# A change to a kernel

A Trainium2 kernel in raw Bass. Each change is traced through the code before it is run; then its result is given, and at the end why.

## The inputs

From the reference program:

~~~python
kernel_name = 'mk_xattn_seq_d2_seqx_r4_44d6f7'
~~~

The reference program's inputs, by name, type and shape:

~~~text
x: float32 [2, 512, 320]
ctx_768: float32 [2, 1024, 192]
L0_xattn_Wq: float32 [320, 320]
L0_xattn_Wk: float32 [192, 320]
L0_xattn_Wv: float32 [192, 320]
L0_xattn_Wq_ca: float32 [4, 320]
L0_xattn_Wk_ca: float32 [192, 320]
L0_xattn_Wv_ca: float32 [192, 320]
L0_xattn_Wout: float32 [320, 320]
L0_xattn_b_out: float32 [320]
L1_xattn_n1_g: float32 [320]
L1_xattn_n1_b: float32 [320]
L1_xattn_q1: float32 [320, 320]
L1_xattn_k1: float32 [320, 320]
L1_xattn_v1: float32 [320, 320]
L1_xattn_o1_w: float32 [320, 320]
L1_xattn_o1_b: float32 [320]
L1_xattn_n2_g: float32 [320]
L1_xattn_n2_b: float32 [320]
L1_xattn_q2: float32 [320, 320]
L1_xattn_k2: float32 [192, 320]
L1_xattn_v2: float32 [192, 320]
L1_xattn_o2_w: float32 [320, 320]
L1_xattn_o2_b: float32 [320]
L1_xattn_n3_g: float32 [320]
L1_xattn_n3_b: float32 [320]
L1_xattn_ff_w1: float32 [320, 2560]
L1_xattn_ff_b1: float32 [2560]
L1_xattn_ff_w2: float32 [1280, 320]
L1_xattn_ff_b2: float32 [320]
~~~

## The kernel

This version passes the check below. Parts that the changes do not touch are left out, as marked.

~~~python
import numpy as np
import concourse.bass as bass
from concourse import mybir
F32 = mybir.dt.float32
F32R = mybir.dt.float32r
ALU = mybir.AluOpType
ACT = mybir.ActivationFunctionType
AX = mybir.AxisListType
B, SQ, D = 2, 512, 320
SK, DC = 1024, 192
TOK = B * SQ
TT = TOK // 128
FTILES = [(0, 128), (128, 128), (256, 64)]
KF = len(FTILES)
CT, CP = 2, 96
NCA = 4
UQ = DC
H0, D0 = 8, 40
H1, D1 = 20, 16
# ... lines 20 to 24 left out
SLOTS = 4
SBANKS = (4, 5, 6)
W0, W1 = D0 + 2, D1 + 1
V0, V1 = H0 * W0 + 64 - W0, H1 * W1 + 32 - W1
OBANK = 7
class Attention:
    def __init__(self, name, heads, d, width, stack, nq, qt, keys, lead):
        self.name, self.heads, self.d = name, heads, d
        self.width = width
        self.g = 128 // width
        self.pairs = self.g // 2
        self.groups = B * heads // self.g
        self.stack, self.inner = stack, self.g // stack
        self.rows = 3 * d
        self.nq, self.qt, self.nqt = nq, qt, nq // qt
        self.keys = keys
        self.row = SK if keys > SQ else SQ
        self.kt = -(-keys // 128)
        self.size = [min(128, keys - 128 * t) for t in range(self.kt)]
        self.chunks = [(c, min(512, keys - c)) for c in range(0, keys, 512)]
        self.items = [(stack * i + e, q, c) for i in range(self.inner) for q in range(self.nqt)
                      for c in range(len(self.chunks)) for e in range(stack)]
        self.per_step = len(self.items) // self.kt
        self.lead = lead
        self.cols = self.g * self.nqt
        self.scale = float(d) ** -0.5
        assert len(self.items) % self.kt == 0
    def base(self, j):
        return 64 * (j % self.stack)
    def column(self, j, q):
# ... lines 55 to 61 stand in the diff
        self.a, self.n, self.number = a, n, number
        self.turn = number % SLOTS
class Stream:
    def __init__(self, name, attentions, number):
        self.name = name
        self.groups = []
        for a in attentions:
            for n in range(a.groups):
                self.groups.append(Group(a, n, number + len(self.groups)))
        self.steps = [(i, t) for i, g in enumerate(self.groups) for t in range(g.a.kt)]
        self.first_step, self.first_pair, pairs, k = {}, {}, 0, 0
        self.item_use, self.flip_use = {}, {}
        for s, (i, t) in enumerate(self.steps):
# ... lines 75 to 84 left out
        self.lead = self.groups[0].a.lead
    def pairs_to(self, i):
        return self.first_pair[i] + self.groups[i].a.kt * self.groups[i].a.pairs
    def chunks_at(self, s):
        reach = [s0 + self.groups[i].a.lead for s0, (i, t) in enumerate(self.steps[:s + 1])]
        before = max([self.lead - 1] + reach[:-1])
# ... lines 91 to 98 left out
S_FIRST = Stream("first", (A_MAIN, A_CA), 0)
S_SELF = Stream("self", (A_SELF,), 16)
S_CROSS = Stream("cross", (A_CROSS,), 26)
def build(nc, ins, out_dram):
    at = [16512]
    def place(name, shape, dt=F32, offset=None):
        size = int(np.prod(shape[1:])) * 4
        if offset is None:
            offset = at[0]
            at[0] += -(-size // 32) * 32
        return nc.alloc_sbuf_tensor_at(name, shape, dt, offset=offset)
    def region(size):
        start = at[0]
        at[0] += size
        return start
    ident = place("ident", [128, 128])
# ... lines 115 to 120 stand in the diff
    w_s2 = place("w_s2", [128, KF, D])
    w_pad_b = place("w_pad_b", [128, 5, D])
    w_pad_a = place("w_pad_a", [128, 5, D])
    act_high = place("act_high", [128, KF, TOK], F32R, offset=first_weight)
    act_low = place("act_low", [128, KF, TOK], F32R, offset=at[0])
# ... lines 126 to 141 stand in the diff
    probs = place("probs", [128, PRING, 2, SQ], F32, offset=r2 + 49152)
# ... lines 143 to 150 stand in the diff
    w2_raw = place("w2_raw", [128, FT, D], F32, offset=r1)
    w1_low = place("w1_low", [128, KF, 2 * FF], F32R, offset=r2)
    w1_high = place("w1_high", [128, KF, 2 * FF], F32R, offset=r2 + 30720)
    ff_low = place("ff_low", [128, FT, SQ], F32R, offset=r2 + 61440)
    ff_high = place("ff_high", [128, FT, SQ], F32R, offset=r2 + 81920)
    w2_low = place("w2_low", [128, FT, D], F32R, offset=r1)
    w2_high = place("w2_high", [128, FT, D], F32R, offset=r1 + 12800)
    gelu = place("gelu", [128, 2, SQ], F32, offset=r1 + 25600)
    split = place("split", [128, RING, 2, SQ], F32R, offset=r2 + 49152)
    ep3 = place("ep3", [32, B, SQ], offset=r2 + 65536)
    maxp = place("maxp", [128, SLOTS, 32])
    negm = place("negm", [128, SLOTS, 16])
    msplit = place("msplit", [16, SLOTS, 2, 128], F32R)
    r5 = region(2048)
    turned = place("turned", [128, SQ], offset=r5)
    recip = place("recip", [128, 32])
    ca_nat = place("ca_nat", [NCA, B, DC], offset=r5)
    r6 = region(3072)
    xhat = place("xhat", [128, 2, 384], offset=r6)
    wqca = place("wqca", [NCA, D], offset=r6)
    q2t = place("q2t", [128, KF, UQ], offset=r6)
    stats = place("stats", [128, 6])
    mv = place("mv", [128, TT, 2])
    rstd = place("rstd", [128, TT])
    std = place("std", [128, TT])
# ... lines 176 to 184 stand in the diff
        return nc.dram_tensor(name, shape, F32, kind="Internal").ap()
    q0_d, x0_d = dram("q0_d", [2, B * D, SQ]), dram("x0_d", [2, B * D, SQ])
    k0_d, cq_d = dram("k0_d", [2, B * D, SK]), dram("cq_d", [2, B * D, UQ])
    q1_d, k1_d = dram("q1_d", [2, B * D, SQ]), dram("k1_d", [2, B * D, SQ])
    q2_d, k2_d = dram("q2_d", [2, B * D, SQ]), dram("k2_d", [2, B * D, SK])
    count = [0]
    def sem(name):
        count[0] += 1
        return nc.alloc_semaphore(name)
    loads = {
        "a": [(act_t[:, :, 0:SQ], ins["x_t"][:, :, 0:SQ]), (w_s0[:], ins["Wq"])],
# ... lines 196 to 205 stand in the diff
    loaded_c, loaded_d = sem("loaded_c"), sem("loaded_d")
    ALL_A, ALL_B, ALL_C, ALL_D = (16 * len(loads[n]) for n in "abcd")
    def rows_of(dst, b, m, c, n):
        f0, fn = FTILES[m]
        return dst[:, b * D + f0:b * D + f0 + fn, c:c + n].rearrange("t f n -> f t n")
    def feat_job(w, parts, ktiles, src, m, b, c, n, dst):
        f0, fn = FTILES[m]
        return dict(kind="s", mm=[(w[0:p, k, f0:f0 + fn], src(k, p)) for k, p in zip(range(ktiles), parts)],
                    m=fn, n=n, src=None, dst=rows_of(dst, b, m, c, n))
    XP = [128, 128, 64]
    CPS = [CP, CP]
    def x_cols(b):
        return lambda k, p: act_t[0:p, k, b * SQ:(b + 1) * SQ]
    def c_cols(b, c):
        return lambda k, p: ctx_t[0:p, k, b * SK + c:b * SK + c + 512]
    def v_job(mm, layer, dst, tile):
        return dict(kind="v", mm=mm, layer=layer, src=None, dst=dst[:, tile, :])
    C_FROM = KF
    def q0_jobs(b):
        return [feat_job(w_s0, XP, KF, x_cols(b), m, b, 0, SQ, q0_d) for m in range(KF)]
    def key_jobs(w, dst, b):
        return [feat_job(w, CPS, CT, c_cols(b, c), m, b, c, 512, dst) for c in (0, 512) for m in range(KF)]
    def value_jobs(w, layer, dst, b):
        return [v_job([(ctx_t[0:CP, k, b * SK + t * 128:b * SK + t * 128 + 128], w[0:CP, k, :]) for k in range(CT)],
                      layer, dst, b * 8 + t) for t in range(8)]
# ... lines 231 to 244 stand in the diff
            for m in range(KF):
# ... lines 246 to 260 stand in the diff
        def __init__(self, name, jobs, banks=(0, 1, 2, 3), vbanks=(4, 5)):
            self.banks, self.vbanks = banks, vbanks
            self.jobs, ns, nv, nm = [], 0, 0, 0
            for at_, j in enumerate(jobs):
                j["at"] = at_
                if j["kind"] == "s":
                    j["i"], ns = ns, ns + 1
                    if j["mm"]:
                        nm += 1
                        j["mm_count"] = nm
                else:
                    j["i"], nv = nv, nv + 1
                    if j["mm"]:
                        nm += 1
                        j["mm_count"] = nm
                self.jobs.append(j)
# ... lines 277 to 282 stand in the diff
        def wait_stored(self, eng):
            for s in range(RING):
                n = len(range(s, self.ns, RING))
                if n:
                    eng.wait_ge(self.stored[s], 16 * n)
# ... lines 288 to 295 stand in the diff
        return ph.jobs[x * n // of:(x + 1) * n // of]
    def split_bank(ph, j):
        return PS[0:j["m"], ph.banks[j["i"] % len(ph.banks)], 0:j["n"]]
    def value_bank(ph, j):
        return PS[:, ph.vbanks[j["i"] % 2], 0:D]
# ... lines 301 to 305 left out
    def pe_projection(pe, ph, jobs=None):
        nb = len(ph.banks)
        for j in ph.jobs if jobs is None else jobs:
            inputs_in(pe, ph, j)
            if not j["mm"]:
                continue
            if j["kind"] == "s":
                if j["i"] >= nb:
                    pe.wait_ge(ph.low, j["i"] - nb + 1)
# ... lines 315 to 319 left out
            for k, (w, a) in enumerate(j["mm"]):
                mm = nc.tensor.matmul(o, w, a, start=(k == 0), stop=(k == len(j["mm"]) - 1))
            mm.then_inc(ph.product, 1)
    def heads_of(v, heads, w):
        return v[:, 0:heads * w].rearrange("p (h w) -> p h w", w=w)
    def act_projection(act, ph):
        for j in ph.jobs:
            inputs_in(act, ph, j)
            if j["mm"]:
                act.wait_ge(ph.product, j["mm_count"])
            i = j["i"]
            if j["kind"] == "s":
                if i >= RING:
                    act.wait_ge(ph.stored[i % RING], 16 * (i // RING))
                nc.scalar.copy(split[0:j["m"], i % RING, 0, 0:j["n"]],
                               split_bank(ph, j) if j["mm"] else j["src"]).then_inc(ph.high, 1)
            else:
                s = value_bank(ph, j)
                if j["layer"] == 0:
                    v, o = s.rearrange("p (h d) -> p h d", d=D0), heads_of(j["dst"], H0, W0)
                    nc.scalar.copy(o[:, :, 1:32], v[:, :, 0:31])
                    nc.scalar.copy(o[:, :, 33:42], v[:, :, 31:40]).then_inc(ph.padded, 1)
                else:
                    nc.scalar.copy(heads_of(j["dst"], H1, W1)[:, :, 1:W1],
                                   s.rearrange("p (h d) -> p h d", d=D1)).then_inc(ph.padded, 1)
    def dve_projection(dve, ph, jobs=None):
        for j in ph.jobs if jobs is None else jobs:
            if j["kind"] == "s":
                i = j["i"]
                dve.wait_ge(ph.high, i + 1)
                nc.vector.tensor_tensor(split[0:j["m"], i % RING, 1, 0:j["n"]],
                                        split_bank(ph, j) if j["mm"] else j["src"],
                                        split[0:j["m"], i % RING, 0, 0:j["n"]].bitcast(F32),
                                        ALU.subtract).then_inc(ph.low, 1)
    def sp_projection(sp, ph, jobs=None):
        for j in ph.jobs if jobs is None else jobs:
            i = j["i"]
            if j["kind"] == "s":
# ... lines 358 to 366 stand in the diff
        n = st.name
        st.score = sem(f"{n}_score")
        st.score_free = sem(f"{n}_score_free")
        st.neg_ready = sem(f"{n}_neg_ready")
        st.m_high = sem(f"{n}_m_high")
        st.pair = sem(f"{n}_pair")
        st.exp = sem(f"{n}_exp")
        st.used = sem(f"{n}_used")
        st.out_read = sem(f"{n}_out_read")
# ... lines 376 to 383 stand in the diff
            if g.a is A_CA:
                g.place = g.n
                g.q_t = q_sl[g.n // 2][:, 512 * (g.n % 2):512 * (g.n % 2) + 512]
                g.k_t = k_sl[g.n // 2][:, 1024 * (g.n % 2):1024 * (g.n % 2) + 1024]
            else:
                s = g.number % SLOTS
# ... lines 390 to 393 left out
            g.loads, g.m_loads = brought[g.place], m_brought[g.turn]
# ... lines 395 to 400 left out
    def sp_load_q(sp, g):
        a = g.a
        for e in range(a.stack):
            r0 = (g.n * a.stack + e) * a.d * a.inner
            both = a.qd[:, r0:r0 + a.d * a.inner, :].rearrange("s (d i) n -> s d (i n)", i=a.inner)
# ... lines 406 to 409 left out
    def sp_load_k(sp, g):
        a = g.a
        for e in range(a.stack):
            r0 = (g.n * a.stack + e) * a.d * a.inner
            both = a.kd[:, r0:r0 + a.d * a.inner, :].rearrange("s (d i) n -> s d (i n)", i=a.inner)
# ... lines 415 to 418 left out
    def sp_load_m(sp, st, i):
# ... lines 420 to 423 left out
        for e in range(a.stack):
            for part in range(2):
                f = a.base(e) + a.rows + part
                sp.dma_start(g.q_t[f:f + 1, 0:cols * a.qt].bitcast(F32).rearrange("o (c n) -> o c n", n=a.qt),
                             msplit[e * cols:(e + 1) * cols, g.turn, part, 0:a.qt].bitcast(F32)).then_inc(
                    m_loaded[g.turn], 16)
    def sp_load(sp, st, i):
        sp_load_k(sp, st.groups[i])
        sp_load_q(sp, st.groups[i])
    def sp_first(sp):
# ... lines 434 to 451 stand in the diff
            if i == nm - 1:
                sp_load_m(sp, st, nm + 1)
            sp.wait_ge(st.pair, st.pairs_to(i))
            if i + SLOTS < nm:
                sp_load(sp, st, i + SLOTS)
            else:
                c = nm + 2 * (i + SLOTS - nm)
                sp_load(sp, st, c)
                sp_load(sp, st, c + 1)
        for i in range(nm + 2, len(st.groups)):
            sp_load_m(sp, st, i)
    def sp_self(sp):
# ... lines 464 to 476 stand in the diff
                sp.wait_ge(st.pair, st.pairs_to(i))
# ... lines 478 to 484 stand in the diff
        sp_projection(sp, crossp)
# ... lines 486 to 497 stand in the diff
                sp.wait_ge(st.pair, st.pairs_to(i))
                sp_load(sp, st, i + SLOTS)
    def pe_attention(pe, st, side=None):
        pe.sem_inc(st.used, PRING)
        def item(i, m):
# ... lines 503 to 506 left out
            if m == 0:
                pe.wait_ge(q_loaded[g.place], g.loads)
# ... lines 509 to 511 left out
            nc.tensor.matmul(PS[0:a.qt, SBANKS[k % 3], 0:cn],
# ... lines 513 to 515 left out
        def flip(i):
# ... lines 517 to 521 left out
            nc.tensor.transpose(PS[0:a.cols, SBANKS[k % 3], 0:a.qt], negm[0:a.qt, g.turn, 0:a.cols],
                                ident[0:a.qt, 0:a.qt]).then_inc(st.score, 1)
        def maxima(chunks, part=0, of=1):
            for c in chunks:
                ended, items = st.chunk(c)
                for i, m in items[part * len(items) // of:(part + 1) * len(items) // of]:
# ... lines 528 to 530 left out
        def scores(i, t, p):
# ... lines 532 to 538 left out
            for half in range(2):
                j = 2 * p + half
                f = a.base(j)
                mm = nc.tensor.matmul(PS[0:sz, 2 * (x % 2) + half, 0:a.nq],
                                      k_view(g)[f:f + a.rows + 2, j // a.stack, t * 128:t * 128 + sz],
                                      q_view(g)[f:f + a.rows + 2, j // a.stack, :], start=True, stop=True)
            mm.then_inc(st.pair, 1)
        def values(i, t, p):
# ... lines 547 to 549 left out
            if t == 0 and p == 0:
                pe.wait_ge(st.out_read, i + 1)
                if a is A_CA and g.n == 0:
# ... lines 553 to 555 left out
            per = a.groups // B
            tile = g.n // per * (a.row // 128) + t
            for half in range(2):
                j = 2 * p + half
                h = g.n % per * a.g + j
                mm = nc.tensor.matmul(PS[w * j:w * j + w, OBANK, 0:a.nq],
                                      a.vc[0:sz, tile, a.vw * h:a.vw * h + w],
                                      probs[0:sz, x % PRING, half, 0:a.nq],
                                      start=(t == 0), stop=(t == a.kt - 1), tile_position=(0, w * j))
            mm.then_inc(st.used, 1)
        for x in range(st.lead):
            maxima([x])
# ... lines 568 to 574 stand in the diff
            for p in range(st.groups[0].a.pairs):
                scores(*st.steps[s], p)
        if one:
            for s in range(0, len(st.steps), 2):
                for u in (s, s + 1):
# ... lines 580 to 592 left out
    def act_attention(act, st):
        act.sem_inc(st.exp, 2)
        x = 0
        for i, t in st.steps:
            a = st.groups[i].a
            for p in range(a.pairs):
                act.wait_ge(st.pair, x + 1)
                act.wait_ge(st.used, x + 1)
                nc.scalar.activation(probs[0:a.size[t], x % PRING, :, 0:a.nq],
                                     PS[0:a.size[t], 2 * (x % 2):2 * (x % 2) + 2, 0:a.nq],
                                     ACT.Exp, scale=a.scale).then_inc(st.exp, 1)
                x += 1
    def dve_attention(dve, st, side=None):
# ... lines 606 to 624 left out
        def halve(i):
# ... lines 626 to 629 left out
            src = PS[0:a.cols, SBANKS[k % 3], 0:a.qt]
            nc.vector.tensor_copy(msplit[0:a.cols, g.turn, 0, 0:a.qt], src).then_inc(st.m_high, 1)
# ... lines 632 to 649 left out
        def normalise(i, part):
# ... lines 651 to 654 left out
            if part == 0:
# ... lines 656 to 659 left out
                nc.vector.transpose(turned[:, 0:a.nq], PS[:, OBANK, 0:a.nq]).then_inc(st.out_read, 1)
# ... lines 661 to 667 left out
            elif part == 3:
                dve.wait_ge(st.norm, 2 * i + 2)
                nc.vector.transpose(a.dest[:, g.n, 0:a.nq], turned[:, 0:a.nq]).then_inc(a.out_done, 1)
# ... lines 671 to 676 left out
        for part in range(4):
            normalise(len(st.groups) - 1, part)
    x_blank, x_filled = sem("x_blank"), sem("x_filled")
    def pool_blank(v, heads, w, ones):
        nc.gpsimd.memset(v[:, :, heads * w:], 0.0)
        for c in ones:
            o = nc.gpsimd.memset(v[:, :, 0:heads * w].rearrange("p t (h w) -> p t h w", w=w)[:, :, :, c:c + 1], 1.0)
        return o
    def pool_x_values(pool):
        pool.wait_ge(second.low, second.ns)
        pool_blank(vxc, H0, W0, (0, 32)).then_inc(x_blank, 1)
        pool.wait_ge(x_blank, 1)
        pool.wait_ge(loaded_x, 16)
# ... lines 690 to 694 left out
    def pool_rows_first(pool):
        for s in range(SLOTS):
            m = nc.gpsimd.memset(k_sl[s][96:128, :].bitcast(F32), 1.0)
        m.then_inc(first_ones, 1)
        pool.wait_ge(first_ones, 1)
    def pool_rows_stacked(pool):
        st = S_FIRST
        pool.wait_ge(st.used, PRING + st.all_pairs)
        pool_blank(v1c, H1, W1, (0,)).then_inc(v1_set, 1)
        pool.wait_ge(v1_set, 1)
# ... lines 705 to 707 left out
        m.then_inc(stack_ones, 1)
        pool.wait_ge(stack_ones, 1)
    ca_prod, ca_evac = sem("ca_prod"), sem("ca_evac")
    ca_chain = sem("ca_chain")
    ca_ready = sem("ca_ready")
    def pe_ca_weights(pe):
        pe.wait_ge(first.low, first.ns)
        for i, w in enumerate((w_kca, w_vca)):
            for m, (f0, fn) in enumerate(FTILES):
                for k in range(CT):
                    both = ctx_t[0:CP, k, :].rearrange("p (b s) -> p b s", b=B)[:, :, SK - NCA:SK]
                    mm = nc.tensor.matmul(PS[0:fn, i, 8 * m:8 * m + 8], w[0:CP, k, f0:f0 + fn], both,
                                          start=(k == 0), stop=(k == CT - 1))
            mm.then_inc(ca_prod, 1)
        pe.wait_ge(ca_evac, 4)
        for b in range(B):
            for m, (f0, fn) in enumerate(FTILES):
                mm = nc.tensor.matmul(PS[0:32, 2 + b, 0:D], vbd[0:fn, b, m, :, :].rearrange("p h t -> p (h t)"),
                                      w_s1[0:fn, m, :], start=(m == 0), stop=(m == KF - 1))
            mm.then_inc(ca_prod, 1)
    def dve_ca_weights(dve):
# ... lines 729 to 737 left out
        for b in range(B):
            dve.wait_ge(ca_prod, 2 + b + 1)
            nc.vector.tensor_copy(vw[:, b, :], PS[0:32, 2 + b, 0:D]).then_inc(ca_evac, 1)
    def pe_ca_tail(pe):
        for b in range(B):
            pe.wait_ge(A_CA.out_done, A_CA.groups)
            if b:
                pe.wait_ge(ca_ready, 5 * b)
            for m, (f0, fn) in enumerate(FTILES):
                for g in range(4):
                    mm = nc.tensor.matmul(PS[0:fn, m, 0:UQ], w_pad_b[:, g, f0:f0 + fn], ca_t[:, b * 4 + g, :],
                                          start=(g == 0), stop=(g == 3))
                mm.then_inc(ca_prod, 1)
            pe.wait_ge(ca_ready, 5 * b + 3)
            for h in range(2):
                for m, (f0, fn) in enumerate(FTILES):
                    mm = nc.tensor.matmul(PS[0:CP, 3, 32 * h:32 * h + 32], q2t[0:fn, m, 96 * h:96 * h + 96],
                                          kbd[0:fn, b, m, :, :].rearrange("p h t -> p (h t)"),
                                          start=(m == 0), stop=(m == KF - 1))
            mm.then_inc(ca_prod, 1)
            pe.wait_ge(ca_evac, 6 + 2 * b + 2)
            for h in range(2):
                mm = nc.tensor.matmul(PS[0:32, 4, 0:SQ], p3[:, b, h, :], onehot[:, h, :],
                                      start=(h == 0), stop=(h == 1))
            mm.then_inc(ca_prod, 1)
    def act_ca_tail(act):
        for b in range(B):
            for m, (f0, fn) in enumerate(FTILES):
                act.wait_ge(ca_prod, 4 + 5 * b + m + 1)
                nc.scalar.copy(q2t[0:fn, m, :], PS[0:fn, m, 0:UQ]).then_inc(ca_ready, 1)
            act.wait_ge(ca_evac, 6 + 2 * b + 1)
            nc.scalar.activation(p3[:, b, :, :], s3[:, :, :], ACT.Exp, scale=A_CA.scale).then_inc(ca_ready, 1)
            act.wait_ge(ca_prod, 4 + 5 * b + 5)
            nc.scalar.copy(ep3[:, b, :], PS[0:32, 4, 0:SQ]).then_inc(ca_ready, 1)
    def dve_ca_tail(dve):
        for b in range(B):
# ... lines 774 to 784 left out
            nc.vector.tensor_reduce(recip[0:CP, 16:32], e, AX.X, ALU.add).then_inc(ca_chain, 1)
            dve.wait_ge(ca_chain, 3 * b + 2)
            nc.vector.reciprocal(recip[0:CP, 0:16], recip[0:CP, 16:32]).then_inc(ca_chain, 1)
            dve.wait_ge(ca_chain, 3 * b + 3)
            nc.vector.tensor_tensor(e, e, recip[0:CP, 0:16].rearrange("p (g o) -> p g o", o=1)
                                    .to_broadcast([CP, 16, NCA]), ALU.mult).then_inc(ca_evac, 1)
    class Join:
        def __init__(self, groups, w, bias, norm, ca):
            self.groups, self.w, self.bias, self.norm, self.ca = groups, w, bias, norm, ca
            self.doubled = norm == 2
            self.ftiles = [(0, 128), (128, 128), (256, 128)] if self.doubled else FTILES
            self.base = norm * TT
            self.end = self.base + TT
        biased = sem("join_biased")
        product = sem("join_product")
        added = sem("join_added")
        chain = sem("join_chain")
        root = sem("join_root")
        normed = sem("join_normed")
        flipped = sem("join_flipped")
        ready = sem("join_ready")
    join0 = Join(4, w_pad_a, 0, 0, True)
    join1 = Join(5, w_pad_b, 1, 1, False)
    join2 = Join(5, w_pad_a, 2, 2, False)
    def pool_bias(pool, jn):
        for t in range(TT):
            o = nc.gpsimd.tensor_tensor(resid[:, t, :], resid[:, t, :], brows[:, jn.bias, :], ALU.add)
        o.then_inc(jn.biased, 1)
    def pe_join(pe, jn, a):
        pe.wait_ge(a.out_done, a.groups)
        if jn.ca:
            pe.wait_ge(ca_ready, 10)
        def product(t):
            b, c = t // 4, (t % 4) * 128
# ... lines 819 to 825 stand in the diff
            mm.then_inc(jn.product, 1)
        def flip(t):
            pe.wait_ge(jn.normed, jn.base + t + 1)
            if t >= 4:
                pe.wait_ge(jn.ready, jn.base + t - 3)
            for m, (f0, fn) in enumerate(jn.ftiles):
                mm = nc.tensor.transpose(PS[0:fn, 4 + t % 4, 128 * m:128 * m + 128], xhat[:, t % 2, f0:f0 + fn],
                                         ident[:, :])
            mm.then_inc(jn.flipped, 1)
        for t in range(TT + 2):
            if t < TT:
                product(t)
            if t >= 2:
                flip(t - 2)
    def dve_join(dve, jn):
        dve.wait_ge(jn.biased, jn.norm + 1)
        for t in range(TT):
            dve.wait_ge(jn.product, jn.base + t + 1)
            nc.vector.tensor_tensor(resid[:, t, :], PS[:, t % 4, 0:D], resid[:, t, :], ALU.add).then_inc(jn.added, 1)
            dve.wait_ge(jn.added, jn.base + t + 1)
            nc.vector.bn_stats(stats[:, :], resid[:, t, :]).then_inc(jn.chain, 1)
            dve.wait_ge(jn.chain, 3 * (jn.base + t) + 1)
            nc.vector.bn_aggr(mv[:, t, :], stats[:, :]).then_inc(jn.chain, 1)
            dve.wait_ge(jn.chain, 3 * (jn.base + t) + 2)
            dve.wait_ge(jn.root, jn.base + t + 1)
            nc.vector.reciprocal(rstd[:, t:t + 1], std[:, t:t + 1]).then_inc(jn.chain, 1)
            dve.wait_ge(jn.chain, 3 * (jn.base + t) + 3)
            if t >= 2:
                dve.wait_ge(jn.flipped, jn.base + t - 1)
# ... lines 855 to 857 left out
            nc.vector.tensor_scalar(xhat[:, t % 2, 0:D], resid[:, t, :], mv[:, t, 0:1], rstd[:, t:t + 1],
                                    ALU.subtract, ALU.mult).then_inc(jn.normed, 1)
    def act_join(act, jn):
        def flipped(t):
            act.wait_ge(jn.flipped, jn.base + t + 1)
# ... lines 863 to 867 left out
            o.then_inc(jn.ready, 1)
        for t in range(TT + 1):
            if t < TT:
                act.wait_ge(jn.chain, 3 * (jn.base + t) + 2)
                nc.scalar.activation(std[:, t:t + 1], mv[:, t, 1:2], ACT.Sqrt, bias=eps[:, :]).then_inc(jn.root, 1)
            if t:
                flipped(t - 1)
    w1_loaded, w2_loaded = sem("w1_loaded"), sem("w2_loaded")
    ff_product, ff_gelu, ff_inner = sem("ff_product"), sem("ff_gelu"), sem("ff_inner")
    split_high, split_low = sem("split_high"), sem("split_low")
    ff_biased, ff_down, ff_out, out_stored = sem("ff_biased"), sem("ff_down"), sem("ff_out"), sem("out_stored")
# ... lines 879 to 903 left out
    def act_split(act, kind, x):
        raw, high, low = ff_parts(kind, x)
# ... lines 906 to 911 left out
        if kind == "act":
            act.wait_ge(join2.ready, join2.end)
# ... lines 914 to 916 left out
    def dve_split(dve, kind, x):
        raw, high, low = ff_parts(kind, x)
        dve.wait_ge(split_high, is_split(kind, x))
        nc.vector.tensor_tensor(low, raw, high.bitcast(F32), ALU.subtract).then_inc(split_low, 1)
# ... lines 921 to 923 left out
    def pe_ff(pe):
        def up(i):
# ... lines 926 to 933 left out
            for part in range(2):
                f0 = part * FF + m * 128
                for n, (w, k, a) in enumerate(UP_TERMS):
                    mm = nc.tensor.matmul(PS[:, 2 * (i % 2) + part, :], w[:, k, f0:f0 + 128], a[:, k, cols],
                                          start=(n == 0), stop=(n == len(UP_TERMS) - 1))
            mm.then_inc(ff_product, 1)
        def down(t):
# ... lines 941 to 945 left out
            for m in range(FT):
                for n, (a, w) in enumerate(((ff_high, w2_high), (ff_high, w2_low), (ff_low, w2_high))):
                    mm = nc.tensor.matmul(PS[:, 4 + t % 4, 0:D], a[:, m, rows], w[:, m, :],
                                          start=(m == 0 and n == 0), stop=(m == FT - 1 and n == 2))
            mm.then_inc(ff_down, 1)
# ... lines 951 to 959 left out
        for part in BEFORE:
# ... lines 961 to 971 left out
    def dve_ff(dve):
        def result(t):
            dve.wait_ge(ff_down, t + 1)
            nc.vector.tensor_tensor(resid[:, t, :], PS[:, 4 + t % 4, 0:D], resid[:, t, :], ALU.add).then_inc(ff_out, 1)
        for part in BEFORE:
            dve_split(dve, *part)
        for i in range(B * FT):
# ... lines 979 to 984 left out
            nc.vector.scalar_tensor_tensor(out=ff_raw[:, m, :], in0=PS[:, 2 * (i % 2), :],
                                           scalar=params[:, 18 + m:19 + m], in1=gelu[:, i % 2, :],
                                           op0=ALU.add, op1=ALU.mult).then_inc(ff_inner, 1)
            for part in after_inner(i):
                dve_split(dve, *part)
# ... lines 990 to 992 left out
    pads_set = sem("pads_set")
    block = nc.Block()
    with block:
        @block.sync
        def _(sp):
            for dst, part in loads["a"]:
                sp.dma_start(dst, part).then_inc(loaded_a, 16)
            for dst, part in loads["c"]:
                sp.dma_start(dst, part).then_inc(loaded_c, 16)
            for dst, part in loads["d"]:
                sp.dma_start(dst, part).then_inc(loaded_d, 16)
            sp_projection(sp, first)
            sp_first(sp)
            sp.wait_ge(ca_evac, 6)
            for dst, name in ((w_s0, "q1"), (w_s1, "k1")):
                sp.dma_start(dst[:], ins[name]).then_inc(loaded_b, 16)
            sp.wait_ge(ca_prod, 4 + 10)
            sp.dma_start(w_pad_b[:], ins["o1_g"]).then_inc(loaded_b, 16)
            sp.wait_ge(join0.product, join0.end)
            sp.dma_start(w_pad_a[:], ins["o2_g"]).then_inc(loaded_b, 16)
            sp_projection(sp, selfp)
            sp.dma_start(w_s0[:], ins["q2"]).then_inc(loaded_b, 16)
            sp_self(sp)
            sp_cross(sp)
            sp.wait_ge(A_CROSS.out_done, A_CROSS.groups)
            sp.dma_start(w1_raw[:], ins["ff_w1"]).then_inc(w1_loaded, 16)
            sp.wait_ge(join2.product, join2.end)
            sp.dma_start(w2_raw[:], ins["ff_w2"]).then_inc(w2_loaded, 16)
            for t in range(TT):
                sp.wait_ge(ff_out, t + 1)
                sp.dma_start(out_dram[t * 128:(t + 1) * 128, :], resid[:, t, :]).then_inc(out_stored, 16)
            sp.wait_ge(out_stored, 16 * TT)
        @block.tensor
        def _(pe):
            pe.wait_ge(loaded_a, ALL_A)
            pe_projection(pe, first)
            pe.wait_ge(loaded_d, ALL_D)
            pe_ca_weights(pe)
            pe.wait_ge(ca_evac, 6)
            pe.wait_ge(first.padded, first.nv)
            pe_attention(pe, S_FIRST, side=second)
            pe.wait_ge(S_FIRST.out_read, 1 + len(S_FIRST.groups))
            pe.wait_ge(loaded_b, ALL_B)
            pe_ca_tail(pe)
            pe_join(pe, join0, A_MAIN)
            pe.wait_ge(loaded_b, ALL_B + 16 * 4)
            pe.wait_ge(join0.ready, join0.end)
            pe_projection(pe, selfp)
            pe.wait_ge(selfp.low, selfp.ns)
            pe_attention(pe, S_SELF, side=selfv)
            pe_join(pe, join1, A_SELF)
            pe.wait_ge(loaded_b, ALL_B + 16 * 5)
# ... lines 1045 to 1051 stand in the diff
        def _(act):
            act.wait_ge(loaded_a, ALL_A)
            act.wait_ge(pads_set, 1)
            act_projection(act, first)
            first.wait_stored(act)
            act_projection(act, second)
            second.wait_stored(act)
            act_attention(act, S_FIRST)
            act.wait_ge(loaded_b, ALL_B)
# ... lines 1061 to 1077 stand in the diff
        @block.vector
        def _(dve):
            dve.wait_ge(loaded_a, ALL_A)
            dve_projection(dve, first)
            dve.wait_ge(loaded_d, ALL_D)
            dve_ca_weights(dve)
            dve_attention(dve, S_FIRST, side=second)
# ... lines 1085 to 1100 stand in the diff
            pool.wait_ge(loaded_b, ALL_B)
            pool_bias(pool, join0)
# ... lines 1103 to 1111 stand in the diff
            for t in range(TT):
                o = nc.gpsimd.tensor_tensor(resid[:, t, :], resid[:, t, :], brows[:, 3, :], ALU.add)
            o.then_inc(ff_biased, 1)
def kernel(**inputs):
    import numpy as _np
# ... lines 1117 to 1164 left out
        "q2": tiles(i[L1 + "q2"][:, by1]), "k2": tiles(i[L1 + "k2"][:, by1], CP), "v2": tiles(i[L1 + "v2"], CP),
# ... lines 1166 to 1181 left out
~~~

## The check

Each version is built for the chip and then run in the instruction-level simulator with its race detector on. The run must end, and the outputs must be finite and agree with the reference within bounds. A version can fail by a data race, a semaphore race, a deadlock, NaN or inf, wrong values, a read of memory that it has not written, or a refusal by the build. The simulator fills memory that was never written with NaN and refuses most reads of bytes that still belong to an earlier tile.

## Change 1, to the kernel above

~~~diff
--- before.py
+++ after.py
@@ -55,7 +55,7 @@
         return (j % self.stack * self.inner + j // self.stack) * self.nqt + q
 A_MAIN = Attention("main", H0, D0, 64, 1, SQ, 128, SK - NCA, 13)
 A_CA = Attention("ca", H0, D0, 64, 1, UQ, 96, SQ, 10)
-A_SELF = Attention("self", H1, D1, 32, 2, SQ, 128, SQ, 7)
+A_SELF = Attention("self", H1, D1, 32, 2, SQ, 128, SQ, 8)
 A_CROSS = Attention("cross", H1, D1, 32, 2, SQ, 128, SK, 12)
 class Group:
     def __init__(self, a, n, number):
@@ -115,6 +115,7 @@
     params = place("params", [128, 38])
     brows = place("brows", [128, 4, D])
     onehot = place("onehot", [CP, 2, SQ])
+    hmask = place("hmask", [128, KF, H0 * NCA])
     first_weight = at[0]
     w_s0 = place("w_s0", [128, KF, D])
     w_s1 = place("w_s1", [128, KF, D])
@@ -126,16 +127,16 @@
     at_act = at[0]
     act_t = place("act_t", [128, KF, TOK])
     resid = place("resid", [128, TT, D])
-    r1 = region(32768)
+    r1 = region(max(16384 + 4 * 2560 + 2 * 2560, 20480 + 6144))
     ctx_t = place("ctx_t", [CP, CT, B * SK], offset=r1)
     w_k0 = place("w_k0", [CP, CT, D], offset=r1 + 16384)
     w_v0 = place("w_v0", [CP, CT, D], offset=r1 + 18944)
-    w_k2 = place("w_k2", [CP, CT, D], offset=r1 + 22528)
-    w_v2 = place("w_v2", [CP, CT, D], offset=r1 + 25088)
-    w_kca = place("w_kca", [CP, CT, D], offset=r1 + 27648)
-    w_vca = place("w_vca", [CP, CT, D], offset=r1 + 30208)
-    hmask = place("hmask", [128, KF, H0 * NCA], offset=r1 + 21504)
-    ca_t = place("ca_t", [128, 8, UQ], offset=r1 + 16384)
+    w_k2 = place("w_k2", [CP, CT, D], offset=r1 + 21504)
+    w_v2 = place("w_v2", [CP, CT, D], offset=r1 + 24064)
+    w_kca = place("w_kca", [CP, CT, D], offset=r1 + 26624)
+    w_vca = place("w_vca", [CP, CT, D], offset=r1 + 29184)
+    out_t = place("out_t", [128, 10, SQ], offset=r1)
+    ca_t = place("ca_t", [128, 8, UQ], offset=r1 + 20480)
     r2 = region(SLOTS * 12288 + PRING * 4096 + 22912 + 22720)
     q_sl = [place(f"q_sl{s}", [128, 1024], F32R, offset=r2 + 12288 * s) for s in range(SLOTS)]
     k_sl = [place(f"k_sl{s}", [128, 2048], F32R, offset=r2 + 12288 * s + 4096) for s in range(SLOTS)]
@@ -143,8 +144,6 @@
     v0c = place("v0c", [128, 2 * 8, V0], offset=r2 + 65536)
     v2c = place("v2c", [128, 2 * 8, V1], offset=r2 + 88448)
     v1c = place("v1c", [128, 2 * 4, V1], offset=r2 + 65536 + 11456)
-    out_a = place("out_a", [128, 10, SQ], offset=r2 + 88448)
-    out_b = place("out_b", [128, 10, SQ], offset=r2 + 65536)
     vxc = place("vxc", [128, 2 * 4, V0], offset=at_act)
     w1_raw = place("w1_raw", [128, KF, 2 * FF], F32, offset=r2)
     ff_raw = place("ff_raw", [128, FT, SQ], F32, offset=r2 + 61440)
@@ -176,9 +175,9 @@
     eps = place("eps", [128, 1])
     kbd = place("kbd", [128, B, KF, H0, NCA])
     vbd = place("vbd", [128, B, KF, H0, NCA])
-    vw = place("vw", [32, B, D], offset=r1 + 27648)
-    p3 = place("p3", [CP, B, 2, 32], offset=r1 + 30208)
-    s3 = place("s3", [CP, 2, 32], offset=r1 + 30720)
+    vw = place("vw", [32, B, D], offset=r1 + 26624)
+    p3 = place("p3", [CP, B, 2, 32], offset=r1 + 29184)
+    s3 = place("s3", [CP, 2, 32], offset=r1 + 29696)
     assert at[0] <= 229344, at[0]
     PS = nc.alloc_psum_tensor("PS", [128, 8, 512], F32)
     def dram(name, shape):
@@ -196,10 +195,11 @@
         "c": [(ctx_t[:, :, 0:SK], ins["ctx_t"][:, :, 0:SK]), (w_k0[:], ins["Wk"]), (w_v0[:], ins["Wv"])],
         "d": [(act_t[:, :, SQ:TOK], ins["x_t"][:, :, SQ:TOK]), (ctx_t[:, :, SK:B * SK], ins["ctx_t"][:, :, SK:B * SK]),
               (wqca[:], ins["Wq_ca"]), (ca_nat[:], ins["ca"]), (w_kca[:], ins["Wk_ca"]), (w_vca[:], ins["Wv_ca"]),
-              (w_s1[:], ins["Wout"]), (hmask[:], ins["hmask"]), (ident[:], ins["ident"])],
+              (w_s1[:], ins["Wout"]), (hmask[:], ins["hmask"]), (ident[:], ins["ident"]),
+              (w_k2[:], ins["k2"]), (w_v2[:], ins["v2"])],
         "b": [(onehot[:], ins["onehot"]), (params[:], ins["params"]), (w_pad_b[:], ins["Wq_g"]),
               (w_pad_a[:], ins["Wout_g"]), (brows[:].rearrange("p a d -> p (a d)"), ins["brows"].partition_broadcast(128)),
-              (w_s2[:], ins["v1"]), (w_k2[:], ins["k2"]), (w_v2[:], ins["v2"])],
+              (w_s2[:], ins["v1"])],
     }
     loaded_x = sem("loaded_x")
     loaded_a, loaded_b = sem("loaded_a"), sem("loaded_b")
@@ -231,14 +231,20 @@
     def first_jobs():
         return q0_jobs(0) + key_jobs(w_k0, k0_d, 0) + value_jobs(w_v0, 0, v0c, 0)
     def second_jobs():
-        jobs = q0_jobs(1) + key_jobs(w_k0, k0_d, 1)
+        split_jobs = q0_jobs(1) + key_jobs(w_k0, k0_d, 1)
         for b in range(B):
-            jobs += [dict(kind="s", mm=None, m=FTILES[m][1], n=SQ, src=x_cols(b)(m, FTILES[m][1]),
-                          dst=rows_of(x0_d, b, m, 0, SQ)) for m in range(KF)]
+            split_jobs += [dict(kind="s", mm=None, m=FTILES[m][1], n=SQ, src=x_cols(b)(m, FTILES[m][1]),
+                                dst=rows_of(x0_d, b, m, 0, SQ)) for m in range(KF)]
         for b in range(B):
-            jobs += [dict(kind="s", mm=[(wqca[:, FTILES[m][0]:FTILES[m][0] + FTILES[m][1]], ca_nat[:, b, :])],
-                          m=FTILES[m][1], n=UQ, src=None, dst=rows_of(cq_d, b, m, 0, UQ)) for m in range(KF)]
-        return jobs + value_jobs(w_v0, 0, v0c, 1)
+            split_jobs += [dict(kind="s", mm=[(wqca[:, FTILES[m][0]:FTILES[m][0] + FTILES[m][1]], ca_nat[:, b, :])],
+                                m=FTILES[m][1], n=UQ, src=None, dst=rows_of(cq_d, b, m, 0, UQ)) for m in range(KF)]
+        split_jobs += key_jobs(w_k2, k2_d, 0) + key_jobs(w_k2, k2_d, 1)
+        whole_jobs = value_jobs(w_v0, 0, v0c, 1) + value_jobs(w_v2, 1, v2c, 0) + value_jobs(w_v2, 1, v2c, 1)
+        jobs = []
+        for i, j in enumerate(split_jobs):
+            jobs.append(j)
+            jobs += whole_jobs[i * len(whole_jobs) // len(split_jobs):(i + 1) * len(whole_jobs) // len(split_jobs)]
+        return jobs
     def self_jobs():
         jobs = []
         for b in range(B):
@@ -246,15 +252,13 @@
                 jobs.append(feat_job(w_s0, XP, KF, x_cols(b), m, b, 0, SQ, q1_d))
                 jobs.append(feat_job(w_s1, XP, KF, x_cols(b), m, b, 0, SQ, k1_d))
         return jobs
-    def self_side_jobs():
+    def self_value_jobs():
         jobs = []
         for b in range(B):
             for t in range(4):
                 jobs.append(v_job([(act_t[0:p, k, (b * 4 + t) * 128:(b * 4 + t + 1) * 128], w_s2[0:p, k, :])
                                    for k, p in enumerate(XP)], 1, v1c, b * 4 + t))
-        return jobs + key_jobs(w_k2, k2_d, 0)
-    def cross_side_jobs():
-        return key_jobs(w_k2, k2_d, 1) + value_jobs(w_v2, 1, v2c, 0) + value_jobs(w_v2, 1, v2c, 1)
+        return jobs
     def cross_jobs():
         return [feat_job(w_s0, XP, KF, x_cols(b), m, b, 0, SQ, q2_d) for b in range(B) for m in range(KF)]
     class Projection:
@@ -277,6 +281,8 @@
             self.ns, self.nv = ns, nv
             self.product = sem(name + "_product")
             self.padded = sem(name + "_padded") if nv else None
+            if not ns:
+                return
             self.high = sem(name + "_high")
             self.low = sem(name + "_low")
             self.stored = [sem(f"{name}_stored{s}") for s in range(RING)]
@@ -288,8 +294,7 @@
     first = Projection("first", first_jobs())
     second = Projection("second", second_jobs(), (0, 1, 2), (3, OBANK))
     selfp = Projection("selfp", self_jobs())
-    selfv = Projection("selfv", self_side_jobs(), (0, 1, 2), (3, OBANK))
-    crossv = Projection("crossv", cross_side_jobs(), (0, 1, 2), (3, OBANK))
+    selfv = Projection("selfv", self_value_jobs(), (), (3, OBANK))
     crossp = Projection("crossp", cross_jobs())
     def share(ph, x, of):
         n = len(ph.jobs)
@@ -358,9 +363,9 @@
                 sp.wait_ge(ph.low, i + 1)
                 sp.dma_start(j["dst"], split[0:j["m"], i % RING, :, 0:j["n"]].bitcast(F32)).then_inc(
                     ph.stored[i % RING], 16)
-    for a, (qd, kd, vc, vw_, dest) in ((A_MAIN, (q0_d, k0_d, v0c, W0, out_a)), (A_CA, (cq_d, x0_d, vxc, W0, ca_t)),
-                                       (A_SELF, (q1_d, k1_d, v1c, W1, out_a)),
-                                       (A_CROSS, (q2_d, k2_d, v2c, W1, out_b))):
+    for a, (qd, kd, vc, vw_, dest) in ((A_MAIN, (q0_d, k0_d, v0c, W0, out_t)), (A_CA, (cq_d, x0_d, vxc, W0, ca_t)),
+                                       (A_SELF, (q1_d, k1_d, v1c, W1, out_t)),
+                                       (A_CROSS, (q2_d, k2_d, v2c, W1, out_t))):
         a.qd, a.kd, a.vc, a.vw, a.dest = qd, kd, vc, vw_, dest
         a.out_done = sem(f"{a.name}_out_done")
     for st in (S_FIRST, S_SELF, S_CROSS):
@@ -376,8 +381,7 @@
         st.norm = sem(f"{n}_norm")
     q_loaded = [sem(f"q_loaded{s}") for s in range(2 * SLOTS)]
     m_loaded = [sem(f"m_loaded{s}") for s in range(SLOTS)]
-    first_ones, stack_ones = sem("first_ones"), sem("stack_ones")
-    v1_set, v2_set = sem("v1_set"), sem("v2_set")
+    first_ones, stack_ones, v1_set = sem("first_ones"), sem("stack_ones"), sem("v1_set")
     brought, m_brought = [0] * (2 * SLOTS), [0] * SLOTS
     for st in (S_FIRST, S_SELF, S_CROSS):
         for g in st.groups:
@@ -434,18 +438,18 @@
         st = S_FIRST
         first.wait_stored(sp)
         sp.wait_ge(first_ones, 1)
-        for i in range(SLOTS):
-            sp_load(sp, st, i)
-        sp.dma_start(resid[:], ins["x"]).then_inc(loaded_x, 16)
+        sp_load(sp, st, 0)
         for x in range(A_MAIN.kt + 1):
             sp_projection(sp, second, share(second, x, st.lead))
-            if x < len(loads["b"]):
-                dst, part = loads["b"][x]
-                sp.dma_start(dst, part).then_inc(loaded_b, 16)
+            if x in (0, 4, 8):
+                sp_load(sp, st, 1 + x // 4)
         sp_load_m(sp, st, 0)
         for x in range(A_MAIN.kt + 1, st.lead):
             sp_projection(sp, second, share(second, x, st.lead))
         second.wait_stored(sp)
+        sp.dma_start(resid[:], ins["x"]).then_inc(loaded_x, 16)
+        for dst, part in loads["b"]:
+            sp.dma_start(dst, part).then_inc(loaded_b, 16)
         nm = A_MAIN.groups
         for i in range(nm):
             sp_load_m(sp, st, i + 1)
@@ -464,13 +468,10 @@
         st = S_SELF
         selfp.wait_stored(sp)
         sp.wait_ge(stack_ones, 1)
-        for i in range(SLOTS):
+        for i in range(SLOTS - 1):
             sp_load(sp, st, i)
-        for x in range(A_SELF.kt + 1):
-            sp_projection(sp, selfv, share(selfv, x, st.lead))
         sp_load_m(sp, st, 0)
-        for x in range(A_SELF.kt + 1, st.lead):
-            sp_projection(sp, selfv, share(selfv, x, st.lead))
+        sp_load(sp, st, SLOTS - 1)
         for i in range(len(st.groups) - 1):
             sp_load_m(sp, st, i + 1)
             if i + SLOTS < len(st.groups):
@@ -478,7 +479,6 @@
                 sp_load(sp, st, i + SLOTS)
     def sp_cross(sp):
         st, before = S_CROSS, S_SELF
-        selfv.wait_stored(sp)
         for i in range(SLOTS):
             sp.wait_ge(before.pair, before.pairs_to(len(before.groups) - SLOTS + i))
             sp_load_k(sp, st.groups[i])
@@ -486,12 +486,7 @@
         crossp.wait_stored(sp)
         for i in range(SLOTS):
             sp_load_q(sp, st.groups[i])
-        for x in range(A_CROSS.kt + 1):
-            sp_projection(sp, crossv, share(crossv, x, st.lead))
         sp_load_m(sp, st, 0)
-        for x in range(A_CROSS.kt + 1, st.lead):
-            sp_projection(sp, crossv, share(crossv, x, st.lead))
-        crossv.wait_stored(sp)
         for i in range(len(st.groups) - 1):
             sp_load_m(sp, st, i + 1)
             if i + SLOTS < len(st.groups):
@@ -568,7 +563,8 @@
             if side is not None:
                 pe_projection(pe, side, share(side, x, st.lead))
         if side is not None:
-            pe.wait_ge(side.low, side.ns)
+            if side.ns:
+                pe.wait_ge(side.low, side.ns)
             pe.wait_ge(side.padded, side.nv)
         one = st.groups[0].a.pairs == 1
         for s in range(2 if one else 1):
@@ -819,7 +815,7 @@
             if t >= 4:
                 pe.wait_ge(jn.added, jn.base + t - 3)
             for g in range(jn.groups):
-                mm = nc.tensor.matmul(PS[:, t % 4, 0:D], a.dest[:, b * jn.groups + g, c:c + 128], jn.w[:, g, :],
+                mm = nc.tensor.matmul(PS[:, t % 4, 0:D], out_t[:, b * jn.groups + g, c:c + 128], jn.w[:, g, :],
                                       start=(g == 0), stop=(g == jn.groups - 1 and not jn.ca))
             if jn.ca:
                 mm = nc.tensor.matmul(PS[:, t % 4, 0:D], ep3[:, b, c:c + 128], vw[:, b, :], start=False, stop=True)
@@ -1045,7 +1041,7 @@
             pe.wait_ge(join1.ready, join1.end)
             pe_projection(pe, crossp)
             pe.wait_ge(crossp.low, crossp.ns)
-            pe_attention(pe, S_CROSS, side=crossv)
+            pe_attention(pe, S_CROSS)
             pe_join(pe, join2, A_CROSS)
             pe_ff(pe)
         @block.scalar
@@ -1061,17 +1057,11 @@
             act_ca_tail(act)
             act_join(act, join0)
             act_projection(act, selfp)
-            selfp.wait_stored(act)
             act.wait_ge(v1_set, 1)
             act_projection(act, selfv)
-            selfv.wait_stored(act)
             act_attention(act, S_SELF)
             act_join(act, join1)
             act_projection(act, crossp)
-            crossp.wait_stored(act)
-            act.wait_ge(v2_set, 1)
-            act_projection(act, crossv)
-            crossv.wait_stored(act)
             act_attention(act, S_CROSS)
             act_join(act, join2)
             act_ff(act)
@@ -1085,16 +1075,17 @@
             dve_ca_tail(dve)
             dve_join(dve, join0)
             dve_projection(dve, selfp)
-            dve_attention(dve, S_SELF, side=selfv)
+            dve_attention(dve, S_SELF)
             dve_join(dve, join1)
             dve_projection(dve, crossp)
-            dve_attention(dve, S_CROSS, side=crossv)
+            dve_attention(dve, S_CROSS)
             dve_join(dve, join2)
             dve_ff(dve)
         @block.gpsimd
         def _(pool):
             nc.gpsimd.memset(eps[:], EPS)
-            pool_blank(v0c, H0, W0, (0, 32)).then_inc(pads_set, 1)
+            pool_blank(v0c, H0, W0, (0, 32))
+            pool_blank(v2c, H1, W1, (0,)).then_inc(pads_set, 1)
             pool.wait_ge(pads_set, 1)
             pool_rows_first(pool)
             pool_x_values(pool)
@@ -1103,9 +1094,6 @@
             pool_rows_stacked(pool)
             pool.wait_ge(join0.normed, join0.end)
             pool_bias(pool, join1)
-            pool.wait_ge(join1.product, join1.end)
-            pool_blank(v2c, H1, W1, (0,)).then_inc(v2_set, 1)
-            pool.wait_ge(v2_set, 1)
             pool.wait_ge(join1.normed, join1.end)
             pool_bias(pool, join2)
             pool.wait_ge(join2.normed, join2.end)
~~~

### Trace

1. The hunks, in order.
   - A_SELF lead goes 7 to 8.
   - hmask gets its own space before `first_weight`.
   - r1 shrinks from 32768 bytes. w_k2, w_v2, w_kca and w_vca move, out_t is new at r1, and ca_t moves to r1+20480.
   - out_a and out_b go. vw, p3 and s3 move.
   - The k2/v2 weight loads move from list "b" to "d".
   - `second_jobs` is interleaved and takes all k2 and v2 jobs. selfv has only value jobs, and crossv is gone.
   - `Projection` returns early when ns is 0. Destinations become out_t, and v2_set goes.
   - sp_first, sp_self and sp_cross are reordered.
   - PE waits `side.low` only if `side.ns`. pe_join reads out_t.
   - ACT loses the `selfp.wait_stored` and `crossp.wait_stored` waits, with the crossv block. DVE loses sides.
   - Pool blanks v2c at the start.

2. Space. `max(16384 + 4 * 2560 + 2 * 2560, 20480 + 6144)` is max(31744, 26624) = 31744, a multiple of 32. That is 1024 less. hmask adds 3*32*4 = 384. The total falls by 640, so `assert at[0] <= 229344` still holds if it held before.

3. Layout of r1.
   - ctx_t is 0..16384, w_k0 to 18944, w_v0 to 21504, w_k2 to 24064, w_v2 to 26624, w_kca to 29184 and w_vca to 31744.
   - out_t is 10*512*4 = 20480 bytes at 0, over ctx_t, w_k0 and part of w_v0. ca_t is 20480..26624, over the w_v0 tail, w_k2 and w_v2.
   - vw is 26624..29184, exactly over w_kca. p3 and s3 lie over w_vca, up to 29952.
   - gelu is 25600..29696 and w2_high ends at 25600, all inside the region.

4. Can DVE write out_t while PE still reads ctx_t? Every ctx_t reader is on PE: first, pe_ca_weights and second. The second jobs are all issued in the lead loop, before `pe.wait_ge(side.low, side.ns)` and `pe.wait_ge(side.padded, side.nv)`. out_t is written only in normalise part 3, after that group's values, whose matmuls come later in PE order. The Trainium skill's TensorE page says MATMULs start and complete in program order. The same argument covers ca_t over w_k2 and w_v2. vw is written behind `dve.wait_ge(ca_prod, 2 + b + 1)`, after the w_kca matmuls. Closed.

5. out_t reuse. Main writes 8 groups (indices 0..7), and join0 reads b*4+g up to 7. Self writes 0..9 and join1 reads b*5+g up to 9. Self's first transpose follows PE values of S_SELF, which PE issues after pe_join(join0). Cross stands the same way behind join1. In the other direction `pe.wait_ge(a.out_done, a.groups)` covers the reads. w2_raw at r1 loads after `sp.wait_ge(join2.product, join2.end)`, past the last out_t read. Closed.

6. Does v2c survive from the second projection to S_CROSS? It holds r2+88448..111168 (16*355*4 = 22720). v0c ends at 88448, v1c runs 76992..88352, ep3 is 65536..69632, probs end at 65536, and vxc is in act_t. ff_high, 81920..102400, comes in the feed-forward part after join2. out_a, the old occupant, is gone. Nothing printed writes it between.

7. v2c blanking. `pool_blank(v0c...)` has no increment and `pool_blank(v2c, H1, W1, (0,)).then_inc(pads_set, 1)` has it. Each Q7 core goes through its instructions in order, and completion needs all eight cores, so the last memset's completion covers v0c too. ACT waits pads_set before any projection and fills columns 1:17. PE reads v2c after `side.padded` reached second.nv. Closed.

8. The second job list. split_jobs: 3 + 6 + 6 + 6 + 12 = 33. whole_jobs: 8 + 8 + 8 = 24. Slices i*24//33 to (i+1)*24//33 cover 0..24 once, giving 57 jobs. mm_count follows list order, the same for PE and ACT. Split banks are 0,1,2 by i%3 and value banks 3,7 by i%2, disjoint from SBANKS 4,5,6. PE's own wait for a value bank is in an unprinted line.
   The share is x*57//13, four or five jobs. PE, DVE and SP all use the same shares. x0 jobs have mm None and still take an i, and PE's `low >= i - 3 + 1` covers the earlier bank user.

9. Inputs of those jobs. PE waits `loaded_d` at ALL_D, now 16*11 = 176, before pe_ca_weights, so w_k2 and w_v2 are there. ACT reads act_t's second half only from job x0, after product waits on q0_jobs(1) that PE issued past that wait. ALL_B is 16*6, and the later waits +16*4 (q1, k1, o1_g, o2_g) and +16*5 (q2) match.

10. sp_first. Load 0 comes before x=0, load 1 after x=0, load 2 after x=4 and load 3 after x=8; `range(A_MAIN.kt + 1)` is 0..8, so all happen. Main has 16 items over kt=8, two per chunk. The lead's chunks 0..12 touch groups 0 and 1, group 1 from chunk 8. Groups 0..3 are batch 0, stored by first. Batch 1 and CA loads follow `second.wait_stored(sp)`.
    Can `sp_load_m(0)` stall SP while ACT needs a stored slot? All s jobs through share 8 are already stored, and share 9 has about three, so group 0's flip near chunk 8 or 9 can be reached if RING is at least that. RING is not printed, and the order load_m after share 8 is unchanged.

11. The resid and "b" loads now follow wait_stored. Pool waits loaded_x only in pool_x_values, and SP waits for nothing of Pool's between first_ones and that load. PE's wait for vxc comes at the CA groups. vxc over act_t is blanked after `second.low >= second.ns` = 33; the value jobs that may remain read only ctx_t. No cycle.

12. selfv has ns=0. `__init__` returns before high, low and stored. Users left: PE (nb=0 used only for kind "s"; low guarded), ACT (padded exists, nv=8), `share(selfv, x, 8)` one job per x. DVE and SP no longer take it, and `selfv.wait_stored` is gone everywhere. Closed.

13. ACT without `selfp.wait_stored(act)`. split and probs share r2+49152, so may exp overwrite a slot whose store is in flight? SP runs `selfp.wait_stored(sp)` and only then the loads of S_SELF. PE waits q_loaded before its first item and issues scores later. ACT waits `st.pair`. The chain stored, SP, q_loaded, PE, pair, ACT orders it. For cross, `crossp.wait_stored(sp)` stands before sp_load_q, giving the same chain. Closed.

14. Self lead 8. Items 16 over kt=4, four per chunk; the lead covers groups 0 and 1. SP issues loads 0,1,2, then load_m(0), which needs group 0's flip, then load 3. Group 2 is first needed by chunk 8 and group 3 by chunk 12. ACT's selfv waits v1_set from Pool, which depends on S_FIRST.used and join0 inputs, not on SP's later stage. Group i+4 starts at chunk 4i+16, step 4i+8, after pairs_to(i) at about step 4i+4. Four turns of msplit suffice for two or three groups ahead. Part of the chunk bookkeeping is unprinted.

15. k2_d. Both batches and both column halves are stored in second. SP passed second.wait_stored long before sp_load_k in sp_cross. PSUM for selfv: bank 3 is free by the selfp.low wait, and bank 7 by join0.ready. S_CROSS starts after crossp.low and join1.ready.

16. No fault follows from the printed lines. The riskiest accesses are exp writes to probs over the split ring without ACT's own store wait, closed by `selfp.wait_stored(sp)` and `crossp.wait_stored(sp)` ahead of the loads that PE awaits, and out_t over ctx_t, closed by the side.low and side.padded waits. The remaining risk lies in the left-out chunk and bank waits. The forecast is a pass.

Verdict before the run: it passes the check (chance of passing: 85 in 100).

### Result

The version failed with a semaphore race.

~~~text
SemaphoreRace: SP (I-356) increments semaphore 102:loaded_b from 96 to 112 and is not ordered after Pool (I-9486)'s wait for it >= 96, which can be met by SP (I-248) (incremented it to 16), SP (I-249) (incremented it to 32), SP (I-250) (incremented it to 48), SP (I-251) (incremented it to 64), SP (I-252) (incremented it to 80), SP (I-253) (incremented it to 96) and also by SP (I-249) (incremented it to 32), SP (I-250) (incremented it to 48), SP (I-251) (incremented it to 64), SP (I-252) (incremented it to 80), SP (I-253) (incremented it to 96) and this update: on hardware the wait may pass after either.
~~~

## Trying a fix

The message sets SP's I-356 (`loaded_b` 96 to 112) against Pool's wait for 96. I-248 to I-253 are the six "b" loads; I-356 is the q1 load behind `sp.wait_ge(ca_evac, 6)`. That wait orders it neither after Pool's `pool.wait_ge(loaded_b, ALL_B)` nor after the six completions, so its early engine increments can fill the count. Moving the loads behind `second.wait_stored(sp)` set this off: before, full-width projection stores followed them and were awaited. Now only the m loads and group loads follow; likely they use fewer engines and leave some completions unobserved. A repair can order q1 after all six. SP's own wait for ALL_B does so for every waiter at 96. The wait for 160 is safe: q2 follows `selfp.low`, which follows PE's wait.

~~~diff
--- before.py
+++ after.py
@@ -1001,4 +1001,5 @@
             sp_first(sp)
             sp.wait_ge(ca_evac, 6)
+            sp.wait_ge(loaded_b, ALL_B)
             for dst, name in ((w_s0, "q1"), (w_s1, "k1")):
                 sp.dma_start(dst[:], ins[name]).then_inc(loaded_b, 16)
~~~

With SP waiting for 96 before it issues q1, every later increment of `loaded_b` is ordered after the six that PE, ACT and Pool count. The six loads are already issued and depend on nothing later, so the wait cannot deadlock, and no total or address changes. The remaining risk is a second fault that this one hid, in the self and cross streams, where stores and loads were reordered and some waits are unprinted. A pass is the likelier outcome. Chance of passing: 78 in 100.

The patched version passed the check.

The run confirms that SP's own wait removes the race, with every address and total unchanged; the patched version was not run on a chip. The patch cures the fault: the next increment follows all six counted loads. It gives up any overlap of the `q1` load with "b" loads still in flight. That m loads and group loads use fewer engines was a guess, resting partly on left-out lines. A separate semaphore for the loads that start with `q1` would be another way to keep them out of the count.

## Why change 1 failed

The rule for DMA increments of one semaphore: an increment that a `wait_ge` did not count must be ordered after that wait, or after the increments that it counted. It comes from the message, and the Trainium skill's DMA page supports it: completion is not FIFO per issuing engine, and DMAs in flight on one semaphore can fill each other's count.

That page also says that a DMA's increment lands only after every earlier write from the same SDMA engine. The later stores that the kernel above awaited have 128 or 64 rows, so by the page's rule they use all 16 engines. Likely that protected the old placement; no run shows it.

A chip could be harmed: Pool could add an unlanded `brows`. The long gap before the `q1` load should make that rare (not run).

The trace in hindsight. Step 9 went wrong: "ALL_B is 16*6, and the later waits +16*4 (q1, k1, o1_g, o2_g) and +16*5 (q2) match." It checked totals and never asked whether the next increment of the same semaphore was ordered after each waiter or after the loads that it counts.

Step 11 noted that the "b" loads now follow `second.wait_stored(sp)` but tested only for a cycle. The printed code showed the danger: between `for dst, part in loads["b"]` and the `q1` load, SP never waits on `loaded_b`. Pool's wait stands after `pool_x_values(pool)`, and Pool signals nothing to SP after it before that load.

Among the recounts that hold are those in steps 2, 3, 6 and 8, with ALL_D in step 9. Step 16's "No fault follows from the printed lines" was too strong, since they left this order unproved, and its list of remaining risks omitted the shared semaphore.

To carry over. When DMA loads are moved past waits and their semaphore also counts later loads, check for every waiter that the next increment is ordered after that wait or after completion of all the counted loads. Matching totals do not show it.
